# A change to a kernel

A Trainium2 kernel in raw Bass. Each change is traced through the code before it is run; then its result is given, and at the end why.

## The inputs

The reference program's inputs, by name, type and shape:

~~~text
x: float32 [12500, 16]
src: int32 [412500]
dst: int32 [412500]
edge_attr_13: float32 [412500, 13]
edge_type_8: int32 [412500]
edge_weight: float32 [412500]
L1_gnn_W1: float32 [8, 16, 16]
L1_gnn_root1: float32 [16, 16]
L1_gnn_b1: float32 [16]
L1_gnn_W2: float32 [8, 16, 16]
L1_gnn_root2: float32 [16, 16]
L1_gnn_b2: float32 [16]
L2_gnn_fnet_w1: float32 [13, 32]
L2_gnn_fnet_b1: float32 [32]
L2_gnn_fnet_w2: float32 [32, 256]
L2_gnn_fnet_b2: float32 [256]
L2_gnn_gru_w_ih: float32 [48, 16]
L2_gnn_gru_w_hh: float32 [48, 16]
L2_gnn_gru_b_ih: float32 [48]
L2_gnn_gru_b_hh: float32 [48]
~~~

## The kernel

This version passes the check below. Parts that the changes do not touch are left out, as marked.

~~~python
from contextlib import ExitStack
import concourse.bass as bass
from concourse import mybir
F32 = mybir.dt.float32
I32 = mybir.dt.int32
BF16 = mybir.dt.bfloat16
ALU = mybir.AluOpType
ACT = mybir.ActivationFunctionType
AX = mybir.AxisListType
P = 128
N, E = 12500, 412500
F = 16
R = 8
FD, HID = 13, 32
NJ = -(-N // P)
NPAD = NJ * P
C = 52
CHUNKS = 62
PAIRS = CHUNKS // 2
T = C * CHUNKS
EP = T * P
assert EP >= E and EP - E < 4 * P and NPAD > N
HALF = C // 2
G = 7
GROUPS = NJ // G
Q = 4
TILES = C // Q
NE = F + R
ACC = F + 1
REPL = 8
BATCHES = [range(a, min(a + 4, TILES)) for a in range(0, TILES, 4)]
GATHERS = 16 * C
EPS = 1e-5
BIG = 9408
class Steps:
    def __init__(self, eng, sem):
        self.eng, self.sem, self.n, self.t, self.per = eng, sem, 0, None, 0
    def did(self, ins):
        ins.then_inc(self.sem, 1)
        self.n += 1
    def settle(self):
        at = self.n if self.t is None else self.t * self.per + (self.n - self.per)
        self.eng.wait_ge(self.sem, at)
    def do(self, ins):
        self.did(ins)
        self.settle()
def loop_pairs(eng, body, steps=None, end=PAIRS):
    n0 = steps.n if steps else 0
    body(0, True)
    if steps:
        steps.per = steps.n - n0
    with eng.Fori(1, end) as t:
        if steps:
            steps.t = t
            n1 = steps.n
        body(t, False)
        if steps:
            assert steps.n - n1 == steps.per
            steps.t = None
            steps.n += (end - 2) * steps.per
def gnn_kernel(nc, x, src, dst, edge_attr, edge_type, edge_weight, W1, root1, b1, W2, root2, b2,
               fw1, fb1, fw2, fb2, w_ih, w_hh, b_ih, b_hh, out):
    ctx = ExitStack()
    with ctx:
        ctx.enter_context(nc.allow_non_contiguous_dma(reason="small weights turned while they load"))
        def sb(name, shape, dt=F32):
            return ctx.enter_context(nc.sbuf_tensor(name, shape, dt))
        def ps(name, width):
            return ctx.enter_context(nc.psum_tensor(name, [P, width], F32))
        def sem(name):
            return ctx.enter_context(nc.semaphore(name))
        def dram(name, shape):
            return nc.dram_tensor(name, shape, F32).ap()
        h_rows = dram("h_rows", (NPAD, F))
        rel_rows = dram("rel_rows", (NPAD * R, F))
        pair_rows = dram("pair_rows", (NPAD, 2 * F))
        xi_rows = dram("xi_rows", (EP, F))
        seg_rows = dram("seg_rows", (EP, F))
        type_rows = dram("type_rows", (EP, R))
        spread_rows = dram("spread_rows", (EP + NPAD, NE))
        node_rows = dram("node_rows", (NPAD, NE))
        count_row = dram("count_row", (NJ, P))
        accs = [dram(f"acc{r}", (NPAD + P, ACC)) for r in range(REPL)]
        SRC, RIDX = sb("SRC", [P, T], I32), sb("RIDX", [P, T], I32)
        SAME, NORM = sb("SAME", [P, T]), sb("NORM", [P, T])
        X, H, TA, TB, AGG = (sb(n, [P, NJ * F]) for n in ("X", "H", "TA", "TB", "AGG"))
        ROOT = sb("ROOT", [P, NJ * F])
        CNT, END, START = sb("CNT", [P, NJ]), sb("END", [P, NJ], I32), sb("START", [P, NJ], I32)
        FULL, OUTDEG, NA, NB = (sb(n, [P, NJ]) for n in ("FULL", "OUTDEG", "NA", "NB"))
        big = sb("big", [P, BIG])
        GB = [sb(f"GB{h}", [P, C * 2 * F]) for h in range(2)]
        OS = [sb(f"OS{h}", [P, C * NE]) for h in range(2)]
        IN = [sb(f"IN{h}", [P, C * F]) for h in range(2)]
        ROWS = [sb(f"ROWS{h}", [P, C * ACC]) for h in range(2)]
        IDX = [sb(f"IDX{h}", [P, C], I32) for h in range(2)]
        EDST = [sb(f"EDST{h}", [P, C], I32) for h in range(2)]
        ETYP = [sb(f"ETYP{h}", [P, C], I32) for h in range(2)]
        EWT = [sb(f"EWT{h}", [P, C]) for h in range(2)]
        KEY, DUP, KT = (sb(n, [P, C]) for n in ("KEY", "DUP", "KT"))
        LOI, HII = sb("LOI", [P, C], I32), sb("HII", [P, C], I32)
        LOB, HIB = sb("LOB", [P, C], BF16), sb("HIB", [P, C], BF16)
        TH = sb("TH", [P, C * R])
        ROWI, COLI = sb("ROWI", [P, 1], I32), sb("COLI", [P, P], I32)
        ROWF, COLF = sb("ROWF", [P, 1]), sb("COLF", [P, P])
        COLB = sb("COLB", [P, P], BF16)
        NONE_HOT = sb("NONE_HOT", [P, P])
        IDENT, LOWER, UPPER = sb("IDENT", [P, P]), sb("LOWER", [P, P]), sb("UPPER", [P, P])
        EDGES = sb("EDGES", [P, 4], I32)
        SMALL = sb("SMALL", [P, 16])
        FIRSTROW, DST0 = sb("FIRSTROW", [P, 1], I32), sb("DST0", [P, 1], I32)
        FIRST = sb("FIRST", [P, NE])
        CO16, A16 = sb("CO16", [P, F]), sb("A16", [P, F])
        CONT_T, A_T, B_T, CARRY_T = (sb(n, [F, P]) for n in ("CONT_T", "A_T", "B_T", "CARRY_T"))
        LAST, CARRY = sb("LAST", [P, F]), sb("CARRY", [P, F])
        BD = {name: sb(f"BD_{name}", [G * F, G * w]) for name, w in
              (("rel", R * F), ("root", F), ("b2", F), ("ih", 3 * F), ("hh", 3 * F))}
        HT = sb("HT", [G * F, P])
        B1, B2 = sb("B1", [P, F]), sb("B2", [P, F])
        BIH, BHH = sb("BIH", [P, 3 * F]), sb("BHH", [P, 3 * F])
        FW1 = sb("FW1", [Q * FD, Q * HID])
        FB1 = sb("FB1", [P, 1])
        FW2IO, FW2 = sb("FW2IO", [P, F * F]), sb("FW2", [P, Q * F * F])
        AT, HIDT = sb("AT", [Q * FD, 4 * P]), sb("HIDT", [P, 4 * P])
        psW = [ps(f"psW{i}", 2 * 512) for i in range(2)]
        psM = ps("psM", 2 * 512)
        psT, psH = ps("psT", 512), ps("psH", 512)
# ... lines 127 to 138 left out
        acc_in = [big[:, r * NJ * ACC:(r + 1) * NJ * ACC] for r in range(4)]
        acc_sum = big[:, 4 * NJ * ACC:5 * NJ * ACC]
# ... lines 141 to 146 left out
        GI = big[:, 0:NJ * 3 * F].rearrange("p (j k) -> p j k", j=NJ)
        GH = big[:, NJ * 3 * F:2 * NJ * 3 * F].rearrange("p (j k) -> p j k", j=NJ)
        def node3(t, w=F):
            return t[:, 0:NJ * w].rearrange("p (j k) -> p j k", j=NJ)
        def cols(t, w):
            return t[:, 0:C * w].rearrange("p (c k) -> p c k", c=C)
        def spread(col, n, w):
            return col.unsqueeze(2).to_broadcast([P, n, w])
        def over(row, n, w):
            return row.unsqueeze(1).to_broadcast([P, n, w])
        PASSES = ["xi", "conv1", "conv2", "edge1", "edge2", "sum3"]
        idx_ready = {q: sem(f"{q}_idx_ready") for q in PASSES}
        gathered = {q: [sem(f"{q}_gathered{h}") for h in range(2)] for q in PASSES}
        scanned = {q: sem(f"{q}_scanned") for q in PASSES}
        stored = {q: [sem(f"{q}_stored{h}") for h in range(2)] for q in PASSES}
        held = {e: sem(f"held_{e}") for e in ("pool", "act", "pe", "dve", "sp")}
        edges_in, x_in, weights_in = sem("edges_in"), sem("x_in"), sem("weights_in")
        conv2_weights_in = sem("conv2_weights_in")
        iota_done, consts_ready, zero_ready = sem("iota_done"), sem("consts_ready"), sem("zero_ready")
        cleared = sem("cleared")
        prepared = sem("prepared")
        dve_step = sem("dve_step")
# ... lines 169 to 175 left out
        totals_ready, offsets_ready = sem("totals_ready"), sem("offsets_ready")
        cont_ready, cont_turned = sem("cont_ready"), sem("cont_turned")
        last_ready, last_turned, carry_ready, carry_turned, carry_out = (
            sem(n) for n in ("last_ready", "last_turned", "carry_ready", "carry_turned", "carry_out"))
        carry_added, ends_in = sem("carry_added"), sem("ends_in")
        starts_out, first_in = sem("starts_out"), sem("first_in")
        msg_in = [sem(f"msg_in{h}") for h in range(2)]
        msg_read, msg_scanned = sem("msg_read"), sem("msg_scanned")
        key_ready, key_spread, eq_done, msg_ready, key_used = (
            sem(n) for n in ("key_ready", "key_spread", "eq_done", "msg_ready", "key_used"))
        merged, rows_ready, scat_idx_ready = sem("merged"), sem("rows_ready"), sem("scat_idx_ready")
        scattered = [sem(f"scattered{i}") for i in range(2)]
        acc_loaded, acc_used = sem("acc_loaded"), sem("acc_used")
        lin_in, lin_turned, lin_copied, lin_mult, lin_out = (
            sem(n) for n in ("lin_in", "lin_turned", "lin_copied", "lin_mult", "lin_out"))
        rel_stored = [sem(f"rel_stored{i}") for i in range(2)]
        attr_in = [sem(f"attr_in{h}") for h in range(2)]
        attr_turned, attr_copied, hid_done, hid_relu, w_ready, w_used, m_reduced = (
            sem(n) for n in ("attr_turned", "attr_copied", "hid_done", "hid_relu", "w_ready", "w_used", "m_reduced"))
        out_ready, out_stored = sem("out_ready"), sem("out_stored")
        LIN = ["rel", "root", "rel", "root", "b2", "ih", "hh", "b2", "ih", "hh"]
        LIN_OF = {"conv1": 0, "conv2": 2, "edge1": 4, "gru1": 5, "edge2": 7, "gru2": 8}
        N_WEIGHTS = 16 * (2 * G + 1 + 3 + 3 * G + 3 * Q)
        fw2_ready, first_placed = sem("fw2_ready"), sem("first_placed")
        def hold(eng, name, s, value):
            eng.wait_ge(s, value)
            eng.sem_inc(held[name], 1)
        block = ctx.enter_context(nc.Block())
        @block.sync
        def _(sp):
            def by_part(a):
                return a.rearrange("(p c) -> p c", p=P)
            sp.dma_start(SRC[:, :], by_part(src)).then_inc(edges_in, 16)
            sp.dma_start(dst_all, by_part(dst)).then_inc(edges_in, 16)
            sp.dma_start(typ_all, by_part(edge_type)).then_inc(edges_in, 16)
# ... lines 211 to 216 left out
            def put(o, i, s=weights_in):
                sp.dma_start(o, i).then_inc(s, 16)
            def conv_weights(W, root, bias, B, s):
                for j in range(G):
                    rows = slice(j * F, (j + 1) * F)
                    put(BD["rel"][rows, j * R * F:(j + 1) * R * F].rearrange("i (r o) -> i r o", r=R),
                        W.rearrange("r i o -> i r o"), s)
                    put(BD["root"][rows, j * F:(j + 1) * F], root, s)
                if bias is not None:
                    put(B[:, :], bias.unsqueeze(0).to_broadcast([P, F]), s)
# ... lines 227 to 235 left out
            for q in range(Q):
                put(FW1[q * FD:(q + 1) * FD, q * HID:(q + 1) * HID], fw1)
                put(FB1[q * HID:(q + 1) * HID, :], fb1.unsqueeze(1))
                put(FW2IO[q * HID:(q + 1) * HID, :], fw2)
            def store_table(n, rows, tile):
                sp.wait_ge(table_ready, n)
                sp.dma_start(rows.rearrange("(p j) d -> p (j d)", p=P), tile).then_inc(table_stored, 16)
            def edge_cols(a, k, w):
                return a.rearrange("(p c) d -> p c d", p=P)[:, bass.ds(k * C, C), :].rearrange("p c d -> p (c d)") if w else \
                    a.rearrange("(p c) -> p c", p=P)[:, bass.ds(k * C, C)]
            def xi_pair(t, first):
                for h in range(2):
# ... lines 248 to 250 left out
                    sp.dma_start(EDST[h][:, :], edge_cols(dst, k, 0)).then_inc(hist_in[h], 16)
                    sp.dma_start(ETYP[h][:, :], edge_cols(edge_type, k, 0)).then_inc(hist_in[h], 16)
                for h in range(2):
                    k = t * 2 + h
                    hold(sp, "sp", scanned["xi"], k + 1)
                    sp.dma_start(edge_cols(type_rows, k, 1), OS[h][:, 0:C * R]).then_inc(types_stored[h], 16)
                    hold(sp, "sp", gathered["xi"][h], (t + 1) * GATHERS)
                    sp.dma_start(edge_cols(xi_rows, k, 1), GB[h][:, 0:C * F]).then_inc(stored["xi"][h], 16)
            store_table(1, h_rows, H[:, :])
            sp.wait_ge(zero_ready, 2)
            sp.dma_start(spread_rows[0:EP, :].rearrange("(p a b) d -> p a (b d)", p=P, a=CHUNKS),
                         zeros.unsqueeze(1).to_broadcast([P, CHUNKS, C * NE])).then_inc(cleared, 16)
            for r in range(REPL):
                sp.dma_start(accs[r].rearrange("(p j) d -> p j d", p=P), over(zeros[:, 0:ACC], NJ + 1, ACC)).then_inc(cleared, 16)
            loop_pairs(sp, xi_pair)
            for h in range(2):
                sp.wait_ge(stored["xi"][h], 16 * PAIRS)
                sp.wait_ge(types_stored[h], 16 * PAIRS)
            sp.wait_ge(hist_copied, 1)
            sp.dma_start(count_row, HIDT[0:NJ, 0:P]).then_inc(hist_stored, 16)
            sp.wait_ge(hist_stored, 16)
            sp.dma_start(CNT[:, :], count_row.rearrange("a b -> (a b)").rearrange("(p j) -> p j", p=P)).then_inc(count_in, 16)
            store_table(2, node_rows, big[:, 0:NJ * NE])
            def msg_pair(t, first):
                for h in range(2):
                    k = t * 2 + h
                    if not first:
                        hold(sp, "sp", msg_read, k - 1)
                    sp.dma_start(GB[h][:, 0:C * NE], edge_cols(spread_rows[0:EP, :], k, 1)).then_inc(msg_in[h], 16)
                    sp.dma_start(IN[h][:, :], edge_cols(xi_rows, k, 1)).then_inc(msg_in[h], 16)
                    sp.dma_start(EWT[h][:, :], edge_cols(edge_weight, k, 0)).then_inc(msg_in[h], 16)
                    sp.dma_start(ETYP[h][:, :], edge_cols(edge_type, k, 0)).then_inc(msg_in[h], 16)
            sp.wait_ge(starts_out, 16 * NJ)
            loop_pairs(sp, msg_pair)
            for i in range(2):
                sp.wait_ge(scattered[i], 16 * Q * TILES * PAIRS)
            for r in range(REPL):
                if r == 4:
                    sp.wait_ge(acc_used, 1)
                sp.dma_start(acc_in[r % 4], accs[r][0:NPAD, :].rearrange("(p j) d -> p (j d)", p=P)).then_inc(acc_loaded, 16)
            def store_rel(call):
                for g in range(GROUPS):
                    sp.wait_ge(lin_out, call * GROUPS + g + 1)
                    sp.dma_start(rel_rows.rearrange("(p j r) d -> p j (r d)", p=P, r=R)[:, g * G:(g + 1) * G, :],
                                 stage[g % 2].rearrange("p (j k) -> p j k", j=G)).then_inc(rel_stored[g % 2], 16)
            def store_pass(name):
                def pair(t, first):
                    for h in range(2):
                        hold(sp, "sp", scanned[name], t * 2 + h + 1)
                        sp.dma_start(edge_cols(seg_rows, t * 2 + h, 1), OS[h][:, 0:C * F]).then_inc(stored[name][h], 16)
                return pair
            store_rel(LIN_OF["conv1"])
            loop_pairs(sp, store_pass("conv1"))
            sp.wait_ge(lin_mult, 2 * GROUPS)
            conv_weights(W2, root2, None, None, conv2_weights_in)
            store_rel(LIN_OF["conv2"])
            loop_pairs(sp, store_pass("conv2"))
            def edge_pass(name, n):
                def load(k, h, t):
                    sp.dma_start(IN[h][:, 0:C * FD], edge_cols(edge_attr, k, 1)).then_inc(attr_in[h], 16)
                def pair(t, first):
                    for h in range(2):
                        hold(sp, "sp", attr_turned, (t * 2 + h + 1) * len(BATCHES) + n * CHUNKS * len(BATCHES))
                        load(t * 2 + h + 2, h, t)
                        hold(sp, "sp", scanned[name], t * 2 + h + 1)
                        sp.dma_start(edge_cols(seg_rows, t * 2 + h, 1), OS[h][:, 0:C * F]).then_inc(stored[name][h], 16)
                for h in range(2):
                    load(h, h, 0)
                loop_pairs(sp, pair, end=PAIRS - 1)
                for h in range(2):
                    sp.wait_ge(scanned[name], CHUNKS - 1 + h)
                    sp.dma_start(edge_cols(seg_rows, CHUNKS - 2 + h, 1), OS[h][:, 0:C * F]).then_inc(stored[name][h], 16)
            store_table(3, pair_rows, big[:, 0:NJ * 2 * F])
            edge_pass("edge1", 0)
# ... lines 325 to 335 left out
        def _(pool):
            nc.gpsimd.memset(EDGES[:, 0:1], -2).then_inc(held["pool"], 1)
            nc.gpsimd.memset(EDGES[:, 1:2], -1).then_inc(held["pool"], 1)
            nc.gpsimd.iota(ROWI[:, :], pattern=[[0, 1]], base=0, channel_multiplier=1).then_inc(held["pool"], 1)
            nc.gpsimd.iota(COLI[:, :], pattern=[[1, P]], base=0, channel_multiplier=0).then_inc(held["pool"], 1)
            pool.wait_ge(held["pool"], 4)
            pool.sem_inc(iota_done, 1)
            def gather(rows, w, slot, c, idx):
                return nc.gpsimd.indirect_dma_start(
                    out=slot[:, c * w:(c + 1) * w], out_offset=None, in_=rows[:, :],
                    in_offset=bass.IndirectOffsetOnAxis(ap=idx, axis=0))
            def scatter(rows, w, slot, c, idx, op=ALU.bypass):
                return nc.gpsimd.indirect_dma_start(
                    out=rows[:, :], out_offset=bass.IndirectOffsetOnAxis(ap=idx, axis=0),
                    in_=slot[:, c * w:(c + 1) * w], in_offset=None, compute_op=op)
            def gather_pass(name, rows, w, freed):
                def pair(t, first):
                    for h in range(2):
                        k = t * 2 + h
                        hold(pool, "pool", idx_ready[name], k + 1)
                        if not first:
                            if freed is None:
                                hold(pool, "pool", stored[name][h], t * 16)
                            else:
                                hold(pool, "pool", freed[0], k - 1)
                        for c in range(C):
                            gather(rows, w, GB[h], c, IDX[h][:, c:c + 1]).then_inc(gathered[name][h], 16)
                return pair
            carries = [0]
            def finish_segments(name, rows, w, dest):
                carries[0] += 1
                n = carries[0]
                pool.wait_ge(carry_out, n)
                for h in range(2):
                    pool.wait_ge(types_stored[h] if name == "types" else stored[name][h], 16 * PAIRS)
                scatter(rows, w, CARRY, 0, FIRSTROW[:, 0:1], ALU.add).then_inc(carry_added, 16)
                pool.wait_ge(carry_added, 16 * n)
                for j in range(NJ):
                    gather(rows, w, dest, j, END[:, j:j + 1]).then_inc(ends_in, 16)
            pool.wait_ge(table_stored, 16)
            loop_pairs(pool, gather_pass("xi", h_rows, F, None))
            finish_segments("types", type_rows, R, type_cnt)
            pool.wait_ge(cleared, 16 * (1 + REPL))
            pool.wait_ge(table_stored, 32)
            gather(node_rows, NE, FIRST, 0, DST0[:, 0:1]).then_inc(first_in, 16)
            for j in range(NJ):
                scatter(spread_rows, NE, big, j, START[:, j:j + 1]).then_inc(starts_out, 16)
            def scatter_pair(t, first):
                for h in range(2):
                    hold(pool, "pool", rows_ready, t * 2 + h + 1)
                    hold(pool, "pool", scat_idx_ready, t * 2 + h + 1)
                    for g in range(TILES):
                        i = h * TILES + g
                        before = i // 2
                        if not (first and before == 0):
                            hold(pool, "pool", scattered[i % 2], t * 16 * Q * TILES + before * 16 * Q)
                        for q in range(Q):
                            c = g * Q + q
                            scatter(accs[(i % 2) * Q + q], ACC, ROWS[h], c, IDX[h][:, c:c + 1], ALU.add)\
                                .then_inc(scattered[i % 2], 16)
            loop_pairs(pool, scatter_pair)
            for name in ("conv1", "conv2"):
                for i in range(2):
                    pool.wait_ge(rel_stored[i], 16 * GROUPS // 2 * (1 if name == "conv1" else 2))
                loop_pairs(pool, gather_pass(name, rel_rows, F, [scanned[name]]))
                finish_segments(name, seg_rows, F, AGG)
            for n, name in ((3, "edge1"), (4, "edge2")):
                pool.wait_ge(table_stored, 16 * n)
                loop_pairs(pool, gather_pass(name, pair_rows, 2 * F, [scanned[name]]))
                finish_segments(name, seg_rows, F, AGG)
            pool.wait_ge(table_stored, 16 * 5)
            loop_pairs(pool, gather_pass("sum3", h_rows, F, [scanned["sum3"]]))
            finish_segments("sum3", seg_rows, F, AGG)
        @block.scalar
        def _(act):
            asked = [0]
            lins = [0]
            def function(o, i, f, **kw):
                asked[0] += 1
                act.wait_ge(to_act, asked[0])
                nc.scalar.activation(o, i, f, **kw).then_inc(from_act, 1)
            def index_pass(name, table):
                def pair(t, first):
                    for h in range(2):
                        if not first:
                            hold(act, "act", gathered[name][h], t * GATHERS)
                        nc.scalar.copy(IDX[h][:, :], table[:, bass.ds((t * 2 + h) * C, C)]).then_inc(idx_ready[name], 1)
                return pair
            def linear(dest, staged=None):
                w = {"rel": R * F, "root": F, "b2": F, "ih": 3 * F, "hh": 3 * F}[LIN[lins[0]]]
                for g in range(GROUPS):
                    n = lins[0] * GROUPS + g + 1
                    act.wait_ge(lin_turned, n)
                    nc.scalar.copy(HT[:, :], psT[0:G * F, 0:P]).then_inc(lin_copied, 1)
                    act.wait_ge(lin_mult, n)
                    if staged is not None and staged * GROUPS // 2 + g // 2 > 0:
                        act.wait_ge(rel_stored[g % 2], 16 * (staged * GROUPS // 2 + g // 2))
                    parts = 2 if G * w > 512 else 1
                    for i in range(parts):
                        o, pw = dest(g), G * w // parts
                        s = psM[:, i * 512:i * 512 + pw]
                        if parts == 2:
                            o = o[:, i * pw:(i + 1) * pw]
                        elif len(o.shape) == 3:
                            s = s.rearrange("p (j k) -> p j k", j=G)
                        last = nc.scalar.copy(o, s)
                    last.then_inc(lin_out, 1)
                lins[0] += 1
            function(NB[:, :], NA[:, :], ACT.Sqrt)
            loop_pairs(act, index_pass("xi", SRC))
            def merge_pair(t, first):
                for h in range(2):
                    k = t * 2 + h
                    if not first:
                        for i in range(2):
                            done = [(TILES + 1) // 2, TILES // 2][i] if h == 0 else TILES
                            hold(act, "act", scattered[i], t * 16 * Q * TILES + (done - TILES) * 16 * Q)
                    for b in range(2):
                        hold(act, "act", merged, k * 2 + b + 1)
                        last = nc.scalar.copy(ROWS[h][:, b * HALF * ACC:(b + 1) * HALF * ACC],
                                              psM[:, b * 512:b * 512 + HALF * ACC])
                        if b == 0:
                            last.then_inc(held["act"], 1)
                    last.then_inc(rows_ready, 1)
            loop_pairs(act, merge_pair)
            function(NB[:, :], NA[:, :], ACT.Sqrt)
            for n, name in enumerate(("conv1", "conv2")):
                linear(lambda g: stage[g % 2], n)
                linear(lambda g: ROOT[:, g * G * F:(g + 1) * G * F])
                loop_pairs(act, index_pass(name, RIDX))
            function(TA[:, :], TB[:, :], ACT.Exp)
            function(NB[:, :], NA[:, :], ACT.Ln)
            function(NB[:, :], NA[:, :], ACT.Sqrt)
            def edge_pass(name, n):
                pairs = index_pass(name, SRC)
                def pair(t, first):
                    pairs(t, first)
                    for h in range(2):
                        for b, tiles in enumerate(BATCHES):
                            at = ((n * CHUNKS + h) * len(BATCHES) + b + 1) + t * 2 * len(BATCHES)
                            w = len(tiles) * P
                            hold(act, "act", attr_turned, at)
                            nc.scalar.copy(AT[:, 0:w], psT[0:Q * FD, 0:w]).then_inc(attr_copied, 1)
                            hold(act, "act", hid_done, at)
                            nc.scalar.activation(HIDT[:, 0:w], psH[:, 0:w], ACT.Relu, bias=FB1[:, 0:1]).then_inc(hid_relu, 1)
                return pair
            for n, name in enumerate(("edge1", "edge2")):
                linear(lambda g: pair_tab[:, g * G:(g + 1) * G, F:2 * F])
                loop_pairs(act, edge_pass(name, n))
                linear(lambda g: GI[:, g * G:(g + 1) * G, :])
                linear(lambda g: GH[:, g * G:(g + 1) * G, :])
                function(GI[:, :, 0:2 * F], GI[:, :, 0:2 * F], ACT.Sigmoid)
                function(TA[:, :], TB[:, :], ACT.Tanh)
            function(NB[:, :], NA[:, :], ACT.Sqrt)
            function(NB[:, :], NA[:, :], ACT.Sqrt)
            loop_pairs(act, index_pass("sum3", SRC))
            function(NB[:, :], NA[:, :], ACT.Sqrt)
        @block.tensor
        def _(pe):
            lins = [0]
            ends = [0]
            lin_asked = [0]
            pe.wait_ge(consts_ready, 1)
            nc.tensor.matmul(psH[0:NJ, 0:P], LOWER[:, 0:NJ], NONE_HOT[:, :], start=True, stop=False)
            def hist_pair(t, first):
                for h in range(2):
                    for b in range(2):
                        n = t * 4 + (h * 2 + b + 1)
                        hold(pe, "pe", hot_ready, n)
                        for c in range(HALF):
                            mm = nc.tensor.matmul(psH[0:NJ, 0:P], hot_hi[b][:, c, :], hot_lo[b][:, c, :],
                                                  start=False, stop=False, skip_group_check=True)
                        mm.then_inc(hot_used, 1)
            pe.wait_ge(cont_ready, 1)
            nc.tensor.matmul(psT[0:F, 0:P], CO16[:, :], IDENT[:, :], start=True, stop=True)
            nc.tensor.matmul(psT[0:F, P:2 * P], A16[:, :], IDENT[:, :], start=True, stop=True).then_inc(cont_turned, 1)
            loop_pairs(pe, hist_pair)
            nc.tensor.matmul(psH[0:NJ, 0:P], LOWER[:, 0:NJ], NONE_HOT[:, :], start=False, stop=True)\
                .then_inc(hist_done, 1)
            pe.wait_ge(totals_ready, 1)
            nc.tensor.matmul(psH[:, 0:1], UPPER[:, :], SMALL[:, 0:1], start=True, stop=True).then_inc(offsets_ready, 1)
            def finish_segments(w):
                ends[0] += 1
                pe.wait_ge(last_ready, ends[0])
                nc.tensor.transpose(psT[0:w, 0:P], LAST[:, 0:w], IDENT[:, :]).then_inc(last_turned, 1)
                pe.wait_ge(carry_ready, ends[0])
                nc.tensor.transpose(psT[:, P:P + w], CARRY_T[0:w, :], IDENT[0:w, 0:w]).then_inc(carry_turned, 1)
            finish_segments(R)
            def merge_pair(t, first):
                for h in range(2):
# ... lines 526 to 540 left out
                    for b in range(2):
                        for c in range(HALF):
                            mm = nc.tensor.matmul(psM[:, b * 512 + c * ACC:b * 512 + (c + 1) * ACC],
                                                  meq[:, b * HALF + c, :], msg[:, b * HALF + c, :], start=True, stop=True)
                        mm.then_inc(merged, 1)
            loop_pairs(pe, merge_pair)
            def linear(source):
                name = LIN[lins[0]]
                w = G * {"rel": R * F, "root": F, "b2": F, "ih": 3 * F, "hh": 3 * F}[name]
                for g in range(GROUPS):
                    n = lins[0] * GROUPS + g
                    if n:
                        pe.wait_ge(lin_out, n)
                    nc.tensor.transpose(psT[0:G * F, 0:P], source[:, g * G * F:(g + 1) * G * F], IDENT[:, :]).then_inc(lin_turned, 1)
                    pe.wait_ge(lin_copied, n + 1)
                    parts = 2 if w > 512 else 1
                    pw = w // parts
                    for i in range(parts):
                        mm = nc.tensor.matmul(psM[:, i * 512:i * 512 + pw], HT[:, :], BD[name][:, i * pw:(i + 1) * pw],
                                              start=True, stop=True)
                    mm.then_inc(lin_mult, 1)
                lins[0] += 1
            def wait_nodes():
                lin_asked[0] += 1
                pe.wait_ge(lin_in, lin_asked[0])
            pe.wait_ge(weights_in, N_WEIGHTS)
            pe.wait_ge(fw2_ready, 1)
            for name in ("conv1", "conv2"):
# ... lines 569 to 573 left out
                finish_segments(F)
            def edge_pass(n):
                def pair(t, first):
                    for h in range(2):
                        hold(pe, "pe", attr_in[h], t * 16 + (n * PAIRS + 1) * 16)
                        for b, tiles in enumerate(BATCHES):
                            at = ((n * CHUNKS + h) * len(BATCHES) + b) + t * 2 * len(BATCHES)
                            if not (first and n == 0 and h == 0 and b == 0):
                                hold(pe, "pe", attr_copied, at)
                            for i, g in enumerate(tiles):
                                mm = nc.tensor.transpose(psT[0:Q * FD, i * P:(i + 1) * P],
                                                         IN[h][:, g * Q * FD:(g + 1) * Q * FD], IDENT[:, :])
                            mm.then_inc(attr_turned, 1)
                            hold(pe, "pe", attr_copied, at + 1)
                            if not (first and n == 0 and h == 0 and b == 0):
                                hold(pe, "pe", hid_relu, at)
                            w = len(tiles) * P
                            nc.tensor.matmul(psH[:, 0:w], FW1[:, :], AT[:, 0:w], start=True, stop=True).then_inc(hid_done, 1)
                            hold(pe, "pe", hid_relu, at + 1)
                            for i, g in enumerate(tiles):
                                at_tile = (n * CHUNKS + h) * TILES + g + t * 2 * TILES
                                slot = (h * TILES + g) % 2
                                if not (first and n == 0 and h == 0 and g < 2):
                                    hold(pe, "pe", w_used, at_tile - 1)
                                for b2 in range(2):
                                    mm = nc.tensor.matmul(psW[slot][:, b2 * 512:(b2 + 1) * 512],
                                                          HIDT[:, i * P:(i + 1) * P], FW2[:, b2 * 512:(b2 + 1) * 512],
                                                          start=True, stop=True)
                                mm.then_inc(w_ready, 1)
                return pair
# ... lines 604 to 613 left out
        def _(dve):
# ... lines 615 to 617 left out
            def ask():
                dve.wait_ge(dve_step, st.n)
                dve.sem_inc(to_act, 1)
                asked[0] += 1
                dve.wait_ge(from_act, asked[0])
            def signal(s):
                dve.wait_ge(dve_step, st.n)
                dve.sem_inc(s, 1)
            def linear_done(calls):
                lin_done[0] += calls
                dve.wait_ge(lin_out, lin_done[0] * GROUPS)
            X3, H3, TA3, TB3, AGG3 = (node3(t) for t in (X, H, TA, TB, AGG))
            def layer_norm():
                st.do(v.tensor_reduce(NA[:, :], X3, AX.X, ALU.add))
                st.do(v.tensor_scalar(NA[:, :], NA[:, :], 1.0 / F, None, ALU.mult))
                st.do(v.tensor_tensor(TA3, X3, spread(NA[:, :], NJ, F), ALU.subtract))
                st.do(v.tensor_tensor(TB[:, :], TA[:, :], TA[:, :], ALU.mult))
                st.do(v.tensor_reduce(NA[:, :], TB3, AX.X, ALU.add))
                st.do(v.tensor_scalar(NA[:, :], NA[:, :], 1.0 / F, EPS, ALU.mult, ALU.add))
                ask()
                st.do(v.reciprocal(NA[:, :], NB[:, :]))
                st.do(v.tensor_tensor(TA3, TA3, spread(NA[:, :], NJ, F), ALU.mult))
                st.do(v.tensor_scalar(H[:, :], TA[:, :], 0.0, None, ALU.max))
# ... lines 641 to 696 left out
            def scans(h, src3, w, k, start, s):
                o = cols(OS[h], w)
                prev = cols(OS[1 - h], w)
                for f in range(w):
                    last = v.tensor_tensor_scan(o[:, :, f], SAME[:, bass.ds(k * C, C)], src3[:, :, f],
                                                0.0 if start else prev[:, C - 1, f:f + 1], ALU.mult, ALU.add)
                last.then_inc(s, 1)
# ... lines 704 to 731 left out
            def finish_segments(name, w, dest):
                ends[0] += 1
                n = ends[0]
                dve.wait_ge(scanned["xi" if name == "types" else name], CHUNKS)
                st.do(v.tensor_copy(LAST[:, 0:w], cols(OS[1], w)[:, C - 1, :]))
                signal(last_ready)
                dve.wait_ge(last_turned, n)
                st.did(v.memset(B_T[:, 0:1], 0.0))
                st.did(v.tensor_tensor(B_T[0:w, 1:P], psT[0:w, 0:P - 1], CONT_T[0:w, 1:P], ALU.mult))
                st.settle()
                st.do(v.tensor_tensor_scan(CARRY_T[0:w, :], A_T[0:w, :], B_T[0:w, :], 0.0, ALU.mult, ALU.add))
                signal(carry_ready)
                dve.wait_ge(carry_turned, n)
                st.do(v.tensor_copy(CARRY[:, 0:w], psT[:, P:P + w]))
                signal(carry_out)
                dve.wait_ge(ends_in, 16 * NJ * n)
                st.do(v.tensor_tensor(node3(dest, w), node3(dest, w), spread(FULL[:, :], NJ, w), ALU.mult))
# ... lines 749 to 776 left out
            def msg_pair(t, first):
                for h in range(2):
# ... lines 779 to 798 left out
                    if not (first and h == 0):
                        hold(dve, "dve", merged, k * 2)
                    st.did(v.tensor_tensor(mm, xi, xj, ALU.mult))
                    st.settle()
# ... lines 803 to 805 left out
                    st.settle()
                    st.did(v.tensor_copy(NORM[:, bass.ds(k * C, C)], DUP[:, :]))
                    st.do(v.reciprocal(dn, dn))
                    st.do(v.tensor_tensor(mm, mm, dn, ALU.mult))
                    dve.sem_inc(msg_read, 1)
                    for g in range(TILES):
                        bank = psW[(h * TILES + g) % 2][:, 0:Q * P].rearrange("p (c k) -> p c k", c=Q)
                        gs = slice(g * Q, (g + 1) * Q)
                        hold(dve, "dve", key_spread, t * 2 * TILES + h * TILES + g + 1)
                        v.tensor_tensor(meq[:, gs, :], bank, spread(KEY[:, gs], Q, P), ALU.is_equal).then_inc(eq_done, 1)
                        hold(dve, "dve", eq_done, t * 2 * TILES + h * TILES + g + 1)
                        st.do(v.tensor_tensor(meq_low, meq[:, gs, :], over(LOWER[:, :], Q, P), ALU.mult))
                        st.did(v.tensor_reduce(DUP[:, gs], meq_low, AX.X, ALU.add))
                    st.settle()
                    dve.sem_inc(msg_ready, 1)
                    st.do(v.tensor_scalar(DUP[:, :], DUP[:, :], 1.0, None, ALU.min))
                    st.do(v.scalar_tensor_tensor(out=TH[:, 0:C], in0=KT[:, :], scalar=float(NPAD), in1=KEY[:, :],
                                                 op0=ALU.add, op1=ALU.subtract))
                    st.do(v.tensor_tensor(DUP[:, :], DUP[:, :], TH[:, 0:C], ALU.mult))
                    if not first:
                        for i in range(2):
                            done = [(TILES + 1) // 2, TILES // 2][i] if h == 0 else TILES
                            hold(dve, "dve", scattered[i], t * 16 * Q * TILES + (done - TILES) * 16 * Q)
                    v.tensor_tensor(IDX[h][:, :], DUP[:, :], KEY[:, :], ALU.add).then_inc(scat_idx_ready, 1)
                    hold(dve, "dve", scat_idx_ready, k + 1)
            loop_pairs(dve, msg_pair, st)
            dve.wait_ge(acc_loaded, 16 * 4)
            st.do(v.tensor_tensor(acc_sum, acc_in[0], acc_in[1], ALU.add))
            st.do(v.tensor_tensor(acc_sum, acc_sum, acc_in[2], ALU.add))
            st.do(v.tensor_tensor(acc_sum, acc_sum, acc_in[3], ALU.add))
            signal(acc_used)
            dve.wait_ge(acc_loaded, 16 * 8)
            for r in range(4):
                st.do(v.tensor_tensor(acc_sum, acc_sum, acc_in[r], ALU.add))
            sum3 = acc_sum.rearrange("p (j k) -> p j k", j=NJ)
            st.did(v.tensor_tensor(X3, X3, sum3[:, :, 0:F], ALU.add))
            st.did(v.tensor_copy(OUTDEG[:, :], sum3[:, :, F]))
            st.settle()
            layer_norm()
            signal(lin_in)
            def scan_pass(name, normed):
                def pair(t, first):
                    for h in range(2):
                        k = t * 2 + h
                        hold(dve, "dve", gathered[name][h], (t + 1) * GATHERS)
                        if not first:
                            hold(dve, "dve", stored[name][h], t * 16)
                        if not (first and h == 0):
                            hold(dve, "dve", scanned[name], k)
                        if normed:
                            st.did(v.tensor_tensor(cols(GB[h], F), cols(GB[h], F), spread(NORM[:, bass.ds(k * C, C)], C, F), ALU.mult))
                            st.settle()
                        scans(h, cols(GB[h], F), F, k, first and h == 0, scanned[name])
                return pair
            for n, name in enumerate(("conv1", "conv2")):
                linear_done(2)
                loop_pairs(dve, scan_pass(name, True), st)
                finish_segments(name, F, AGG)
                st.do(v.tensor_tensor(AGG[:, :], AGG[:, :], ROOT[:, :], ALU.add))
                st.do(v.tensor_tensor(AGG3, AGG3, over((B1, B2)[n][:, :], NJ, F), ALU.add))
                if n == 0:
                    st.do(v.tensor_scalar(H[:, :], AGG[:, :], 0.0, None, ALU.max))
                    signal(lin_in)
            st.do(v.tensor_reduce(NA[:, :], AGG3, AX.X, ALU.max))
            st.do(v.tensor_tensor(TB3, AGG3, spread(NA[:, :], NJ, F), ALU.subtract))
# ... lines 871 to 875 left out
            layer_norm()
            def edge_pass(name, n):
                def mult(t, h, g):
                    at = t * 2 * TILES + (n * CHUNKS + h) * TILES + g
                    hold(dve, "dve", w_ready, at + 1)
                    if g >= 3:
                        hold(dve, "dve", m_reduced, at - 2)
                    bank = psW[(h * TILES + g) % 2][:, :].rearrange("p (c o i) -> p c o i", c=Q, o=F)
                    xs = cols(GB[h], 2 * F)[:, g * Q:(g + 1) * Q, 0:F].unsqueeze(2).to_broadcast([P, Q, F, F])
                    v.tensor_tensor(prod[g % 3].rearrange("p (c o i) -> p c o i", c=Q, o=F), bank, xs, ALU.mult).then_inc(w_used, 1)
                def reduce(t, h, g):
                    hold(dve, "dve", w_used, t * 2 * TILES + (n * CHUNKS + h) * TILES + g + 1)
                    v.tensor_reduce(m_edge[:, g * Q:(g + 1) * Q, :], prod[g % 3].rearrange("p (c o i) -> p c o i", c=Q, o=F),
                                    AX.X, ALU.add).then_inc(m_reduced, 1)
                def pair(t, first):
                    for h in range(2):
                        k = t * 2 + h
                        hold(dve, "dve", gathered[name][h], (t + 1) * GATHERS)
                        if not (first and h == 0):
                            hold(dve, "dve", scanned[name], k)
                        mult(t, h, 0)
                        for g in range(1, TILES):
                            mult(t, h, g)
                            reduce(t, h, g - 1)
                        reduce(t, h, TILES - 1)
                        hold(dve, "dve", m_reduced, t * 2 * TILES + (n * CHUNKS + h + 1) * TILES)
                        st.did(v.tensor_tensor(m_edge, m_edge, cols(GB[h], 2 * F)[:, :, F:2 * F], ALU.add))
                        st.settle()
                        if not first:
                            hold(dve, "dve", stored[name][h], t * 16)
                        scans(h, m_edge, F, k, first and h == 0, scanned[name])
                return pair
# ... lines 908 to 947 left out
_INS = ['x', 'src', 'dst', 'edge_attr_13', 'edge_type_8', 'edge_weight', 'L1_gnn_W1', 'L1_gnn_root1', 'L1_gnn_b1',
        'L1_gnn_W2', 'L1_gnn_root2', 'L1_gnn_b2', 'L2_gnn_fnet_w1', 'L2_gnn_fnet_b1', 'L2_gnn_fnet_w2',
        'L2_gnn_fnet_b2', 'L2_gnn_gru_w_ih', 'L2_gnn_gru_w_hh', 'L2_gnn_gru_b_ih', 'L2_gnn_gru_b_hh']
def kernel(**inputs):
# ... lines 952 to 959 left out
    for name in _INS:
# ... lines 961 to 965 left out
        args.append(nc.dram_tensor(f"in_{name}_dram", a.shape, _mybir.dt.from_np(a.dtype), kind="ExternalInput").ap())
    out = nc.dram_tensor("out_0_dram", (N, F), F32, kind="ExternalOutput").ap()
# ... lines 968 to 971 left out
~~~

## The check

Each version is built for the chip and then run in the instruction-level simulator with its race detector on. The run must end, and the outputs must be finite and agree with the reference within bounds. A version can fail by a data race, a semaphore race, a deadlock, NaN or inf, wrong values, a read of memory that it has not written, or a refusal by the build. The simulator fills memory that was never written with NaN and refuses most reads of bytes that still belong to an earlier tile.

## Change 1, to the kernel above

~~~diff
--- before.py
+++ after.py
@@ -27,7 +27,9 @@
 TILES = C // Q
 NE = F + R
 ACC = F + 1
-REPL = 8
+SET = 13
+SETS = C // SET
+assert SETS % 2 == 0
 BATCHES = [range(a, min(a + 4, TILES)) for a in range(0, TILES, 4)]
 GATHERS = 16 * C
 EPS = 1e-5
@@ -80,7 +82,7 @@
         spread_rows = dram("spread_rows", (EP + NPAD, NE))
         node_rows = dram("node_rows", (NPAD, NE))
         count_row = dram("count_row", (NJ, P))
-        accs = [dram(f"acc{r}", (NPAD + P, ACC)) for r in range(REPL)]
+        accs = [dram(f"acc{r}", (NPAD + P, ACC)) for r in range(2 * SET)]
         SRC, RIDX = sb("SRC", [P, T], I32), sb("RIDX", [P, T], I32)
         SAME, NORM = sb("SAME", [P, T]), sb("NORM", [P, T])
         X, H, TA, TB, AGG = (sb(n, [P, NJ * F]) for n in ("X", "H", "TA", "TB", "AGG"))
@@ -185,7 +187,7 @@
             sem(n) for n in ("key_ready", "key_spread", "eq_done", "msg_ready", "key_used"))
         merged, rows_ready, scat_idx_ready = sem("merged"), sem("rows_ready"), sem("scat_idx_ready")
         scattered = [sem(f"scattered{i}") for i in range(2)]
-        acc_loaded, acc_used = sem("acc_loaded"), sem("acc_used")
+        acc_loaded, acc_used = [sem(f"acc_loaded{i}") for i in range(4)], sem("acc_used")
         lin_in, lin_turned, lin_copied, lin_mult, lin_out = (
             sem(n) for n in ("lin_in", "lin_turned", "lin_copied", "lin_mult", "lin_out"))
         rel_stored = [sem(f"rel_stored{i}") for i in range(2)]
@@ -260,7 +262,7 @@
             sp.wait_ge(zero_ready, 2)
             sp.dma_start(spread_rows[0:EP, :].rearrange("(p a b) d -> p a (b d)", p=P, a=CHUNKS),
                          zeros.unsqueeze(1).to_broadcast([P, CHUNKS, C * NE])).then_inc(cleared, 16)
-            for r in range(REPL):
+            for r in range(2 * SET):
                 sp.dma_start(accs[r].rearrange("(p j) d -> p j d", p=P), over(zeros[:, 0:ACC], NJ + 1, ACC)).then_inc(cleared, 16)
             loop_pairs(sp, xi_pair)
             for h in range(2):
@@ -283,11 +285,11 @@
             sp.wait_ge(starts_out, 16 * NJ)
             loop_pairs(sp, msg_pair)
             for i in range(2):
-                sp.wait_ge(scattered[i], 16 * Q * TILES * PAIRS)
-            for r in range(REPL):
-                if r == 4:
-                    sp.wait_ge(acc_used, 1)
-                sp.dma_start(acc_in[r % 4], accs[r][0:NPAD, :].rearrange("(p j) d -> p (j d)", p=P)).then_inc(acc_loaded, 16)
+                sp.wait_ge(scattered[i], 8 * C * CHUNKS)
+            for r in range(2 * SET):
+                if r >= 4:
+                    sp.wait_ge(acc_used, r - 3)
+                sp.dma_start(acc_in[r % 4], accs[r][0:NPAD, :].rearrange("(p j) d -> p (j d)", p=P)).then_inc(acc_loaded[r % 4], 16)
             def store_rel(call):
                 for g in range(GROUPS):
                     sp.wait_ge(lin_out, call * GROUPS + g + 1)
@@ -375,7 +377,7 @@
             pool.wait_ge(table_stored, 16)
             loop_pairs(pool, gather_pass("xi", h_rows, F, None))
             finish_segments("types", type_rows, R, type_cnt)
-            pool.wait_ge(cleared, 16 * (1 + REPL))
+            pool.wait_ge(cleared, 16 * (1 + 2 * SET))
             pool.wait_ge(table_stored, 32)
             gather(node_rows, NE, FIRST, 0, DST0[:, 0:1]).then_inc(first_in, 16)
             for j in range(NJ):
@@ -384,15 +386,14 @@
                 for h in range(2):
                     hold(pool, "pool", rows_ready, t * 2 + h + 1)
                     hold(pool, "pool", scat_idx_ready, t * 2 + h + 1)
-                    for g in range(TILES):
-                        i = h * TILES + g
-                        before = i // 2
+                    for g in range(SETS):
+                        before = (h * SETS + g) // 2
                         if not (first and before == 0):
-                            hold(pool, "pool", scattered[i % 2], t * 16 * Q * TILES + before * 16 * Q)
-                        for q in range(Q):
-                            c = g * Q + q
-                            scatter(accs[(i % 2) * Q + q], ACC, ROWS[h], c, IDX[h][:, c:c + 1], ALU.add)\
-                                .then_inc(scattered[i % 2], 16)
+                            hold(pool, "pool", scattered[g % 2], t * 16 * C + before * 16 * SET)
+                        for q in range(SET):
+                            c = g * SET + q
+                            scatter(accs[(g % 2) * SET + q], ACC, ROWS[h], c, IDX[h][:, c:c + 1], ALU.add)\
+                                .then_inc(scattered[g % 2], 16)
             loop_pairs(pool, scatter_pair)
             for name in ("conv1", "conv2"):
                 for i in range(2):
@@ -448,8 +449,7 @@
                     k = t * 2 + h
                     if not first:
                         for i in range(2):
-                            done = [(TILES + 1) // 2, TILES // 2][i] if h == 0 else TILES
-                            hold(act, "act", scattered[i], t * 16 * Q * TILES + (done - TILES) * 16 * Q)
+                            hold(act, "act", scattered[i], t * 16 * C - (1 - h) * 8 * C)
                     for b in range(2):
                         hold(act, "act", merged, k * 2 + b + 1)
                         last = nc.scalar.copy(ROWS[h][:, b * HALF * ACC:(b + 1) * HALF * ACC],
@@ -467,21 +467,29 @@
             function(NB[:, :], NA[:, :], ACT.Ln)
             function(NB[:, :], NA[:, :], ACT.Sqrt)
             def edge_pass(name, n):
-                pairs = index_pass(name, SRC)
+                def index(k, h):
+                    return nc.scalar.copy(IDX[h][:, :], SRC[:, bass.ds(k * C, C)]).then_inc(idx_ready[name], 1)
+                def chunk(t, h):
+                    for b, tiles in enumerate(BATCHES):
+                        at = ((n * CHUNKS + h) * len(BATCHES) + b + 1) + t * 2 * len(BATCHES)
+                        w = len(tiles) * P
+                        hold(act, "act", attr_turned, at)
+                        nc.scalar.copy(AT[:, 0:w], psT[0:Q * FD, 0:w]).then_inc(attr_copied, 1)
+                        hold(act, "act", hid_done, at)
+                        nc.scalar.activation(HIDT[:, 0:w], psH[:, 0:w], ACT.Relu, bias=FB1[:, 0:1]).then_inc(hid_relu, 1)
                 def pair(t, first):
-                    pairs(t, first)
                     for h in range(2):
-                        for b, tiles in enumerate(BATCHES):
-                            at = ((n * CHUNKS + h) * len(BATCHES) + b + 1) + t * 2 * len(BATCHES)
-                            w = len(tiles) * P
-                            hold(act, "act", attr_turned, at)
-                            nc.scalar.copy(AT[:, 0:w], psT[0:Q * FD, 0:w]).then_inc(attr_copied, 1)
-                            hold(act, "act", hid_done, at)
-                            nc.scalar.activation(HIDT[:, 0:w], psH[:, 0:w], ACT.Relu, bias=FB1[:, 0:1]).then_inc(hid_relu, 1)
-                return pair
+                        chunk(t, h)
+                        hold(act, "act", gathered[name][h], (t + 1) * GATHERS)
+                        index(t * 2 + h + 2, h)
+                for h in range(2):
+                    index(h, h)
+                loop_pairs(act, pair, end=PAIRS - 1)
+                for h in range(2):
+                    chunk(PAIRS - 1, h)
             for n, name in enumerate(("edge1", "edge2")):
                 linear(lambda g: pair_tab[:, g * G:(g + 1) * G, F:2 * F])
-                loop_pairs(act, edge_pass(name, n))
+                edge_pass(name, n)
                 linear(lambda g: GI[:, g * G:(g + 1) * G, :])
                 linear(lambda g: GH[:, g * G:(g + 1) * G, :])
                 function(GI[:, :, 0:2 * F], GI[:, :, 0:2 * F], ACT.Sigmoid)
@@ -824,19 +832,16 @@
                     st.do(v.tensor_tensor(DUP[:, :], DUP[:, :], TH[:, 0:C], ALU.mult))
                     if not first:
                         for i in range(2):
-                            done = [(TILES + 1) // 2, TILES // 2][i] if h == 0 else TILES
-                            hold(dve, "dve", scattered[i], t * 16 * Q * TILES + (done - TILES) * 16 * Q)
+                            hold(dve, "dve", scattered[i], t * 16 * C - (1 - h) * 8 * C)
                     v.tensor_tensor(IDX[h][:, :], DUP[:, :], KEY[:, :], ALU.add).then_inc(scat_idx_ready, 1)
                     hold(dve, "dve", scat_idx_ready, k + 1)
             loop_pairs(dve, msg_pair, st)
-            dve.wait_ge(acc_loaded, 16 * 4)
-            st.do(v.tensor_tensor(acc_sum, acc_in[0], acc_in[1], ALU.add))
-            st.do(v.tensor_tensor(acc_sum, acc_sum, acc_in[2], ALU.add))
-            st.do(v.tensor_tensor(acc_sum, acc_sum, acc_in[3], ALU.add))
-            signal(acc_used)
-            dve.wait_ge(acc_loaded, 16 * 8)
-            for r in range(4):
-                st.do(v.tensor_tensor(acc_sum, acc_sum, acc_in[r], ALU.add))
+            dve.wait_ge(merged, 2 * CHUNKS)
+            st.do(v.memset(acc_sum, 0.0))
+            for r in range(2 * SET):
+                dve.wait_ge(acc_loaded[r % 4], 16 * (r // 4 + 1))
+                st.do(v.tensor_tensor(acc_sum, acc_sum, acc_in[r % 4], ALU.add))
+                signal(acc_used)
             sum3 = acc_sum.rearrange("p (j k) -> p j k", j=NJ)
             st.did(v.tensor_tensor(X3, X3, sum3[:, :, 0:F], ALU.add))
             st.did(v.tensor_copy(OUTDEG[:, :], sum3[:, :, F]))
~~~

### Trace

1. The diff in order:
- `REPL = 8` goes; `SET = 13`, `SETS = 4` come.
- `accs` grows to 26 DRAM tensors.
- `acc_loaded` becomes four semaphores.
- The clearing loop makes 26 copies on `cleared`.
- SP's final `scattered` wait becomes `8 * C * CHUNKS`, and its loads into `acc_in[r % 4]` run over 26 r.
- Pool waits for `16 * (1 + 2 * SET)`, and `scatter_pair` issues 13 scatters per set.
- ACT's `merge_pair` wait changes form.
- ACT's `edge_pass` refills `IDX[h]` after each chunk instead of at the start of the next pair.
- DVE's wait before `IDX[h]` changes form, and its sum starts from a memset of `acc_sum` after `merged`.

2. Clearing. SP issues one clear of `spread_rows` and 26 of `accs`, so `cleared` ends at 27*16 = 432. Pool waits for 16*27 = 432. The waited value is the full total, so no partial completion can meet it. Each acc has 98*128+128 = 12672 rows, and the source `over(zeros[:, 0:ACC], NJ + 1, ACC)` fills 128*99 = 12672. `zeros` is defined in lines left out. The printed reuse is guarded only by Pool's total, which was updated.

3. Scatter counts. One set gives 13*16 = 208. A chunk has two sets per parity, so 416 per semaphore and 832 = 16*C per pair. First trip, h=0: g=0,1 have `before` 0 and skip the wait; g=2,3 wait for 208. For h=1, g=0,1 wait for 416 and g=2,3 for 624. At t=1, g=0 waits for 832. At t=30, h=1, g=3 it is 24960+624 = 25584, and that set brings the total to 25792. SP's wait is 8*52*62 = 25792, equal to the old 16*4*13*31. Each wait demands everything issued so far on that semaphore.

4. Can two accumulates touch one acc at once? The target is `accs[(g % 2) * SET + q]`, with q 0..12: indices 0..12 for even g and 13..25 for odd g. Sets g and g+1 may overlap on different tensors; g+2 waits for all of g. The Trainium skill's DMA page says that an accumulate beside another access of the same bytes loses writes, and asks for a wait on the earlier semaphore; that wait is there. Within one scatter, duplicate destinations go to `NPAD + KT` by the unchanged `DUP` formula. The setup of `KT` is left out.

5. Column coverage: c = g*13+q covers 0..51 once. ROWS slices are c*17..(c+1)*17, up to 884 = C*ACC, in bounds.

6. Reuse of ROWS and IDX in the message pass. For h=0 at t, the wait is `t*832 - 416`. Chunk 2t-2 ends at (t-1)*832+416, the same number. For h=1 it is t*832, exactly the end of chunk 2t-1. At t=1: 416, then 832. At t=30: 24544, then 24960. Could increments of a later chunk fill a count early? Pool must see the earlier set's whole total before issuing the next set on the same semaphore. It also needs `rows_ready` and `scat_idx_ready` for the new chunk, which come after these waits when the same half is reused. For h=0, chunk 2t-1 may run, but its first set on a parity starts only after that parity has reached the value. The counts are unambiguous.

7. Does ACT, Pool and DVE waiting on one another form a cycle? At t=1, h=0, ACT and DVE need chunk 0 scattered. Pool issued it from `rows_ready` 1 and `scat_idx_ready` 1, both earlier. No cycle arises.

8. Loads. For r=0..3, SP starts loads at once, each on its own semaphore. r=4 waits for `acc_used` 1, signalled after DVE summed `acc_in[0]`. r=5 needs 2; r=25 needs 22, signalled after r=21, which used slot 1 = 25%4. DVE waits for `acc_loaded[r % 4]` at 16*(r//4+1): r=4 gives 32, r=25 gives 112 on slot 1, whose loads are 1,5,...,25, seven of them. The next load on a slot starts only after DVE passed the previous wait. `signal` first waits for `dve_step`, so the read has ended. SP and DVE alternate without a cycle.

9. The new write, `st.do(v.memset(acc_sum, 0.0))`, may come before any `acc_loaded`. Bytes: NJ*ACC = 1666 words, so `acc_sum` is big[6664:8330], inside BIG 9408. Who may still read there? `meq` and `msg` may lie in `big` (their layout is left out), and PE reads them. `dve.wait_ge(merged, 2 * CHUNKS)` wants 124; PE increments twice per chunk, so 124 comes only with the last matmul of chunk 61. PE's earlier matmuls, key spreads included, are covered, since the Trainium skill's TensorE page says matmuls start and complete in program order.

10. Other readers of `big`: Pool's scatter to `spread_rows` ended before `sp.wait_ge(starts_out, 16 * NJ)`, and DVE consumes messages loaded after that. ACT reads psM and writes ROWS, a buffer of its own; the in-flight scatters read ROWS and IDX. DVE's reads of `meq_low` are settled before `msg_ready`. The memset touches nothing live in the printed code. The SP loads into big[0:6664] follow the full `scattered` total, which follows `rows_ready`, hence `merged`.

11. Is `acc_sum` complete before its first read? `st.do` waits on the memset's own step, and each add settles. All 26 replicas enter once; sums differ from before only by fp32 order.

12. ACT's edge pass: prologue `index(0,0)`, `index(1,1)`. At t=0: `chunk(0,0)`, then wait `gathered[0]` 832, then chunk 2 into IDX[0]; likewise half 1 with chunk 3. At t=29 it writes indices 60 and 61, after gathers of 58 and 59 (30*832 = 24960). `end=PAIRS - 1` runs t=0..29, then `chunk(30, h)` processes 60 and 61. So 62 indices and 62 chunks; `bass.ds(61*52, 52)` ends at 3224 = T. In the last chunk, `at` for n=0, h=1, b=3 is 8+240 = 248 = 62*4.

13. Does ACT's later gather wait block? At t, h=0 it waits for gather 2t. Pool issues that given `idx_ready` 2t+1, produced one trip earlier, and `scanned` 2t-1, meaning chunk 2t-2 scanned. DVE's scan of 2t-2 needs weights from hidden rows ACT already made. For h=1, gather 2t+1 needs chunk 2t-1 scanned, again earlier work. `stored` comes from SP, whose `attr_turned` for those chunks has passed. No wait in this ring reaches forward.

14. Could IDX be rewritten under a gather? Each rewrite waits for all 52 gathers of that half. The next gathers on `gathered[h]` need the new index, so the count cannot overshoot. The prologue writes follow `linear`, after the previous pass's segments were finished. GB reuse keeps Pool's `scanned` wait.

15. Space: no SBUF or PSUM tensor grows. Three semaphores are added; the printed names stay below the 256 on the core, of which some are reserved. The memset is fp32 on VectorE in SBUF, legal.

16. Weighing: no fault follows from a printed line. The riskiest new access is the early memset of `acc_sum`, closed by `dve.wait_ge(merged, 2 * CHUNKS)`; next is the earlier rewrite of IDX, closed by `(t + 1) * GATHERS`. The forecast is a pass, with residual doubt in the omitted layout of `big` and `zeros`.

Verdict before the run: it passes the check (chance of passing: 88 in 100).

### Result

The version passed the check.

## Why change 1 passed

A near version failed with a data race:

~~~text
RaceCondition: Single-core race (core 0)
WRITE(big) without proper synchronization with prior op READ(big) which is PE instruction #9628, but this WRITE is only synchronized with PE instructions through #9627.
Prior Instruction I-9445 :  PE Matmult out=[dt.float32@psM_set:[[1024, 128], [1, 17]]] in=[dt.float32@big_set+7168:[[9408, 128], [1, 17]], dt.float32@big_set:[[9408, 128], [1, 128]]] start_tensor_calc=True stop_tensor_calc=True tile_size=(128, 128) tile_position=(0, 0) 
Current Instruction I-12292 : DVE Memset out=[dt.float32@big_set+6664:[[9408, 128], [1, 1666]]] mode=Const constant=0  update:S[dve_step]++1
~~~

From that version to this one:

~~~diff
--- before.py
+++ after.py
@@ -837,4 +837,5 @@
                     hold(dve, "dve", scat_idx_ready, k + 1)
             loop_pairs(dve, msg_pair, st)
+            dve.wait_ge(merged, 2 * CHUNKS)
             st.do(v.memset(acc_sum, 0.0))
             for r in range(2 * SET):
~~~

The easiest place to break is `st.do(v.memset(acc_sum, 0.0))`. `acc_sum` is big[6664:8330], since 98 * 17 = 1666 and 4 * 1666 = 6664. The message shows a PE matmul, I-9445, reading 17 words at big+7168, inside that range, for a psM product. This is likely a message operand of `merge_pair`.

For chunk 61 the loop's own `hold(dve, "dve", merged, k * 2)` demands only 122, which covers chunks up to 60. After that chunk's `msg_ready`, DVE waits for no further matmul. The added `dve.wait_ge(merged, 2 * CHUNKS)` demands 124, the total of two increments per chunk. It is therefore met only when the last chunk's merge matmuls have completed.

The near version lacks exactly this line. Its memset I-12292 was synchronised with PE only through #9627, while the read was #9628.

Before the change, DVE's first write to `acc_sum` stood behind `dve.wait_ge(acc_loaded, 16 * 4)`. Those loads followed SP's full `scattered` wait, which followed `rows_ready` and so `merged`. The memset comes ahead of any `acc_loaded` wait and loses that chain.

The rule comes from the message: a write must be ordered after an earlier read of the same bytes on another engine. The overview skill page also calls unsynced concurrent access a real hazard.

The trace in hindsight. The forecast was right. Step 9 decided it: it placed the memset at big[6664:8330], asked whether PE still reads there, and closed the question with `merged` at 124. The near run confirms that danger.

Steps 9 and 10 rested on the left-out layout of `big`; the message now places a PE matmul operand at offset 7168. Step 2 rested on the left-out definition of `zeros`, and step 4 on the setup of `KT`. The pass shows that neither broke this simulated run, without showing their lines. It also settles for the simulator the doubts about the `IDX` rewrite and the scatter counts. Behaviour on the chip is not run.

To carry over. When an accumulator in reused scratch is newly initialised before its input loads, check that the new first write still waits for the last trip's readers on other engines, since the old load wait may have been what ordered them.
